# A change to a kernel

A Trainium2 kernel in raw Bass. Each change is traced through the code before it is run; then its result is given, and at the end why.

## The inputs

The reference program's inputs, by name, type and shape:

~~~text
x: float32 [64, 128, 256]
ctx_512: float32 [64, 128, 128]
fside_BxSxS_0: float32 [64, 128, 128]
L0_xattn_a_ln1_g: float32 [256]
L0_xattn_a_ln1_b: float32 [256]
L0_xattn_a_ln2_g: float32 [128]
L0_xattn_a_ln2_b: float32 [128]
L0_xattn_a_Wq: float32 [256, 256]
L0_xattn_a_bq: float32 [256]
L0_xattn_a_Wk: float32 [128, 256]
L0_xattn_a_bk: float32 [256]
L0_xattn_a_Wv: float32 [128, 256]
L0_xattn_a_bv: float32 [256]
L0_xattn_a_Wo: float32 [256, 256]
L0_xattn_a_bo: float32 [256]
L0_xattn_v_ln1_g: float32 [256]
L0_xattn_v_ln1_b: float32 [256]
L0_xattn_v_ln2_g: float32 [128]
L0_xattn_v_ln2_b: float32 [128]
L0_xattn_v_Wq: float32 [256, 256]
L0_xattn_v_bq: float32 [256]
L0_xattn_v_Wk: float32 [128, 256]
L0_xattn_v_bk: float32 [256]
L0_xattn_v_Wv: float32 [128, 256]
L0_xattn_v_bv: float32 [256]
L0_xattn_v_Wo: float32 [256, 256]
L0_xattn_v_bo: float32 [256]
L0_xattn_ln_g: float32 [256]
L0_xattn_ln_b: float32 [256]
L0_xattn_fc_W: float32 [256, 256]
L0_xattn_fc_b: float32 [256]
~~~

## The kernel

This version passes the check below. Parts that the changes do not touch are left out, as marked.

~~~python
import concourse.bass as bass
from concourse import mybir
from contextlib import ExitStack
FP32 = mybir.dt.float32
F32R = mybir.dt.float32r
ALU = mybir.AluOpType
ACT = mybir.ActivationFunctionType
AX = mybir.AxisListType
EPS = 1e-5
P = 128
WARM_UP = 24
RING = 4
def xattn_kernel(nc, x, ctx_in, fside, w_q, w_kv, w_o, fc_w, vector_cols, bias_rows, out):
    B, S, DT = x.shape
    E = w_q.shape[2]
    KT = DT // P
    KE = E // P
    PAIRS = B // 2
    SCALE = float(E) ** -0.5
    NORMS, BIASES = 8, 12
    LN1, LN2, LNF = (0, 3), (2, 5), 6
    BO, BFC = (0, 1), 2
# ... lines 23 to 27 left out
    with es:
        def sb(name, shape, dt=FP32):
            return es.enter_context(nc.sbuf_tensor(name, shape, dt))
        def pb(name):
            return es.enter_context(nc.psum_tensor(name, [P, 512], FP32))
        def sem(name):
            return es.enter_context(nc.semaphore(name))
        ident = sb("ident", [P, P])
        mean_dt = sb("mean_dt", [P, P])
# ... lines 37 to 40 left out
        cols = sb("cols", [P, 2 * NORMS + BIASES])
        shift_less_gain = sb("shift_less_gain", [P, NORMS])
        bias_cols = cols[:, 2 * NORMS:2 * NORMS + BIASES]
        rows = sb("rows", [1, 3, E])
        wq = sb("wq", [P, 2, KT, E])
        wkv = sb("wkv", [P, 2, 2, E])
        wo = sb("wo", [P, 2, KE, DT])
        wf = sb("wf", [P, KT, DT])
        gained_q = sb("gained_q", [P, 2, KT, E])
        gained_kv = sb("gained_kv", [P, 2, 2, E])
        row_sum = sb("row_sum", [P, BIASES])
        added_row = sb("added_row", [P, BIASES])
        scaled_f = sb("scaled_f", [P, KT, DT])
        f2 = sb("f2", [P, KT, DT])
        q2T = sb("q2T", [P, 2, KE, DT])
        k2T = sb("k2T", [P, 2, KE, P])
        v2T = sb("v2T", [P, 2, KE, P])
        m_hi = sb("m_hi", [P, 2, KT, P], F32R)
        m_lo = sb("m_lo", [P, 2, KT, P], F32R)
# ... lines 60 to 95 left out
        result = sb("result", [P, 2, 2, DT])
        bank_xT, bank_cT, bank_s, bank_pT = pb("bank_xT"), pb("bank_cT"), pb("bank_s"), pb("bank_pT")
        bank_ac, bank_u, bank_y, bank_f = pb("bank_ac"), pb("bank_u"), pb("bank_y"), pb("bank_f")
        ident_made, consts_made, half_made = sem("ident_made"), sem("consts_made"), sem("half_made")
        cols_in, rows_in = sem("cols_in"), sem("rows_in")
        wq_in, wkv_in, wo_in, wf_in = sem("wq_in"), sem("wkv_in"), sem("wo_in"), sem("wf_in")
        diff_made, q_gained, kv_gained = sem("diff_made"), sem("q_gained"), sem("kv_gained")
        sums_made, sums_biased, rows_made = sem("sums_made"), sem("sums_biased"), sem("rows_made")
        q_turned, k_turned, v_turned = sem("q_turned"), sem("k_turned"), sem("v_turned")
        q2T_made, k2T_made, v2T_made = sem("q2T_made"), sem("k2T_made"), sem("v2T_made")
        f_scaled, f_means_made, f_folded = sem("f_scaled"), sem("f_means_made"), sem("f_folded")
        m_made, o_made = sem("m_made"), sem("o_made")
        hi_made, lo_made = sem("hi_made"), sem("lo_made")
        loaded = [sem(f"loaded{s}") for s in range(RING)]
        stored = [sem(f"stored{s}") for s in range(2)]
# ... lines 111 to 127 left out
        def is_pair(p):
            return not isinstance(p, int) or 0 <= p < PAIRS
        def wait_pairs(eng, semaphore, count):
            if not isinstance(count, int) or count > 0:
                eng.wait_ge(semaphore, count)
        def run_periods(eng, period, behind, ahead, skip=0, before={}):
            first = behind + skip
            rounds = (PAIRS - ahead - first) // RING
            after = first + rounds * RING
            for t in range(-ahead, first):
                before.get(t, lambda: None)()
                period(t, t)
            with eng.Fori(first, after - RING + 1, RING) as base:
                for j in range(RING):
                    period(base + j, first + j)
            for t in range(after, PAIRS + behind):
                period(t, t)
        q_banks, bank_k, bank_v, bank_sums = (bank_xT, bank_pT), bank_cT, bank_s, (bank_ac, bank_y)
        bank_m, bank_o, bank_fm = bank_u, bank_y, bank_f
        QK = 4 * KE
        def row_at(i, a, e):
            return (2 * i + a) * KE + e
        block = es.enter_context(nc.Block())
        @block.sync
        def _(sp):
            sp.dma_start(cols[:, :], vector_cols).then_inc(cols_in, 16)
            sp.dma_start(wq[:, :, :, :], w_q.rearrange("a (k p) e -> p a k e", p=P)).then_inc(wq_in, 16)
            sp.dma_start(wkv[:, :, :, :], w_kv.rearrange("a i p e -> p a i e")).then_inc(wkv_in, 16)
            def load(p, s):
                wait_pairs(sp, cn_ready, p - RING + 1)
                arrived = loaded[s % RING]
                sp.dma_start(x_all[:, bass.ds(p, 1), :, :], x_pairs[bass.ds(p, 1)].rearrange("p s b d -> s p b d")).then_inc(arrived, 16)
                sp.dma_start(raw[:, s % RING, 0, :, :], c_pairs[bass.ds(p, 1)].rearrange("p s b d -> s (p b) d")).then_inc(arrived, 16)
                sp.dma_start(raw[:, s % RING, 1, :, :], f_pairs[bass.ds(p, 1)].rearrange("p s b d -> s (p b) d")).then_inc(arrived, 16)
            def period(t, s):
                if is_pair(t - 4):
                    sp.wait_ge(out_ready, t - 4 + 1)
                    sp.dma_start(out_pairs[bass.ds(t - 4, 1)].rearrange("p s b d -> s (p b) d"),
                                 result[:, s % 2, :, :]).then_inc(stored[s % 2], 16)
                if is_pair(t + 5):
                    load(t + 5, s + 5)
            def load_wo():
                sp.dma_start(wo[:, :, :, :], w_o.rearrange("a (k p) d -> p a k d", p=P)).then_inc(wo_in, 16)
            def load_wf():
                sp.dma_start(rows[:, :, :], bias_rows).then_inc(rows_in, 16)
                sp.dma_start(wf[:, :, :], fc_w.rearrange("(k p) d -> p k d", p=P)).then_inc(wf_in, 16)
            run_periods(sp, period, 4, 5, before={-3: load_wf, -2: load_wo})
            for s in range(2):
                sp.wait_ge(stored[s], 16 * (PAIRS // 2))
        @block.gpsimd
        def _(pool):
            pool.memset(ident[:, :], 0.0).then_inc(ident_made, 1)
            pool.memset(eps[:, :], EPS)
            pool.memset(one[:, :], 1.0)
            pool.memset(minus_half[:, :], -0.5).then_inc(half_made, 1)
            pool.wait_ge(ident_made, 1)
            pool.affine_select(out=ident[:, :], in_=ident[:, :], compare_op=ALU.not_equal, fill=1.0,
                               base=0, pattern=[[-1, P]], channel_multiplier=1).then_inc(ident_made, 1)
            def norm_scalars(p, mv, mv_done, var_eps, var_done, rstd, rstd_done, prod, prod_done, offset, ready):
                pool.wait_ge(mv_done, p + 1)
                rows = var_eps.shape[1]
                pool.tensor_tensor(var_eps, mv[:, :, 1], eps[:, 0:rows], ALU.add).then_inc(var_done, 1)
                pool.wait_ge(var_done, p + 1)
                pool.tensor_tensor(rstd, var_eps, minus_half[:, 0:rows], ALU.pow).then_inc(rstd_done, 1)
                pool.wait_ge(rstd_done, p + 1)
                pool.tensor_tensor(prod, mv[:, :, 0], rstd, ALU.mult).then_inc(prod_done, 1)
                pool.wait_ge(prod_done, p + 1)
                pool.tensor_tensor(offset, one[:, 0:rows], prod, ALU.subtract).then_inc(ready, 1)
            pool.wait_ge(half_made, 1)
            def period(t, s):
                if is_pair(t + 2):
                    p, w = t + 2, s % 2
                    wait_pairs(pool, xn_ready, p - 1)
                    norm_scalars(p, in_mv[:, w], in_mv_done, in_var_eps[:, w], in_var_done, in_rstd[:, w],
                                 in_rstd_done, in_mean_rstd[:, w], in_prod_done, in_offset[:, w], in_norm_ready)
                    pool.wait_ge(in_norm_ready, p + 1)
                    wait_pairs(pool, ac_done, p - 3)
                if is_pair(t - 2):
                    w = s % 2
                    norm_scalars(t - 2, y_mv[:, w], y_mv_done, y_var_eps[:, w], y_var_done, y_rstd[:, w],
                                 y_rstd_done, y_mean_rstd[:, w], y_prod_done, y_offset[:, w], y_norm_ready)
                if is_pair(t + 2):
                    w, r = s % 2, (s + 2) % RING
                    for a in range(2):
                        for b in range(2):
                            i = 2 + 2 * a + b
                            last = pool.tensor_scalar(cn[:, r, a, b, :], raw[:, r, a, b, :], in_rstd[:, w, i:i + 1],
                                                      in_offset[:, w, i:i + 1], ALU.mult, ALU.add)
                    last.then_inc(cn_ready, 1)
                if is_pair(t):
                    w = s % 2
                    pool.wait_ge(inv_ready, t + 1)
                    wait_pairs(pool, pT_done, t - 1)
                    pool.tensor_tensor(attn[:, w], exps[:, w], inv_sum[:, w].unsqueeze(2).to_broadcast([P, 4, P]),
                                       ALU.mult).then_inc(attn_ready, 1)
            run_periods(pool, period, 2, 2)
        @block.scalar
        def _(act):
            def make_q2T():
                act.wait_ge(rows_made, 1)
                for a in range(2):
                    act.wait_ge(q_turned, a + 1)
                    for e in range(KE):
                        act.activation(q2T[:, a, e, :], q_banks[a][:, e * DT:(e + 1) * DT], ACT.Identity,
                                       bias=added_row[:, row_at(0, a, e):row_at(0, a, e) + 1]).then_inc(q2T_made, 1)
            def make_v2T():
                act.wait_ge(rows_made, 2)
                act.wait_ge(v_turned, 1)
                for a in range(2):
                    for e in range(KE):
                        at = (a * KE + e) * P
                        act.activation(v2T[:, a, e, :], bank_v[:, at:at + P], ACT.Identity,
                                       bias=added_row[:, row_at(2, a, e):row_at(2, a, e) + 1]).then_inc(v2T_made, 1)
            def make_m_hi():
                act.wait_ge(m_made, 1)
                act.activation(flat(m_hi), bank_m[:, :], ACT.Copy, scale=SCALE).then_inc(hi_made, 1)
            def make_o_f_hi():
                act.wait_ge(o_made, 1)
                act.activation(flat(o_hi), bank_o[:, :], ACT.Copy).then_inc(hi_made, 1)
                act.wait_ge(f_folded, 1)
                act.activation(flat(f_hi), flat(f2), ACT.Copy).then_inc(hi_made, 1)
            def make_v2T_m_hi():
                make_v2T()
                make_m_hi()
            make_q2T()
            def period(t, s):
                w, v = s % 2, (s + 1) % 2
                if is_pair(t - 3):
                    act.wait_ge(yT_done, t - 3 + 1)
                    act.activation(flat(yT_hi[v]), bank_ac[:, :], ACT.Copy).then_inc(yhi_ready, 1)
                if is_pair(t + 1):
                    act.wait_ge(xT_done, t + 1 + 1)
                    wait_pairs(act, u_done, t + 1 - 1)
                    act.activation(flat(xT_hi[v]), bank_xT[:, :], ACT.Copy).then_inc(xhi_ready, 1)
                if is_pair(t - 1):
                    act.wait_ge(pT_done, t - 1 + 1)
                    wait_pairs(act, ac_done, t - 1 - 1)
                    act.activation(flat(attnT[:, v]), bank_pT[:, :], ACT.Copy).then_inc(attnT_ready, 1)
                if is_pair(t + 1):
                    act.wait_ge(cT_done, t + 1 + 1)
                    wait_pairs(act, s_done, t + 1 - 1)
                    act.activation(flat(cT[:, v]), bank_cT[:, :], ACT.Copy).then_inc(cT_ready, 1)
                if is_pair(t + 2):
                    act.wait_ge(in_norm_ready, t + 2 + 1)
                    wait_pairs(act, xT_done, t + 2 - 1)
                    for b in range(2):
                        last = act.activation(xn[:, w, b, :], x_all[:, bass.ds(t + 2, 1), b, :], ACT.Identity,
                                              bias=in_offset[:, w, b:b + 1], scale=in_rstd[:, w, b:b + 1])
                    last.then_inc(xn_ready, 1)
                if is_pair(t - 1):
                    act.wait_ge(ac_done, t - 1 + 1)
                    wait_pairs(act, y_done, t - 1 - 1)
                    act.activation(flat(acT_hi[v]), bank_ac[:, :], ACT.Copy).then_inc(achi_ready, 1)
                if is_pair(t):
                    act.wait_ge(max_ready, t + 1)
                    wait_pairs(act, attn_ready, t - 1)
                    for i in range(4):
                        last = act.activation(exps[:, w, i, :], bank_s[:, i * P:(i + 1) * P], ACT.Exp,
                                              bias=neg_max[:, w, i:i + 1], accum_out=exp_sum[:, w, i:i + 1])
                    last.then_inc(exp_ready, 1)
                if is_pair(t + 1):
                    act.wait_ge(u_done, t + 1 + 1)
                    wait_pairs(act, s_done, t + 1 - 1)
                    act.activation(flat(uT[:, v]), bank_u[:, :], ACT.Copy).then_inc(uT_ready, 1)
                if is_pair(t - 2):
                    act.wait_ge(y_norm_ready, t - 2 + 1)
                    for b in range(2):
                        last = act.activation(yn[:, w, b, :], y[:, (s - 2) % RING, b, :], ACT.Identity,
                                              bias=y_offset[:, w, b:b + 1], scale=y_rstd[:, w, b:b + 1])
                    last.then_inc(yn_ready, 1)
            run_periods(act, period, 3, 2, before={-1: make_v2T_m_hi, 1: make_o_f_hi})
        @block.vector
        def _(dve):
            dve.memset(mean_dt[:, :], 1.0 / DT)
            dve.memset(mean_dc[:, :], 1.0 / P).then_inc(consts_made, 1)
            dve.wait_ge(cols_in, 16)
            dve.tensor_tensor(shift_less_gain[:, :], cols[:, NORMS:2 * NORMS], cols[:, 0:NORMS],
                              ALU.subtract).then_inc(diff_made, 1)
            def added_rows(n, cs, parts):
                dve.wait_ge(sums_made, n)
                dve.tensor_tensor(row_sum[:, cs], bank_sums[n - 1][:, cs], bias_cols[:, cs], ALU.add).then_inc(sums_biased, 1)
                dve.wait_ge(sums_biased, n)
                for lo, hi, width in parts:
                    last = dve.tensor_scalar(added_row[:, lo:hi], row_sum[:, lo:hi], 1.0 / width, None, ALU.mult)
                last.then_inc(rows_made, 1)
            dve.wait_ge(wq_in, 16)
            for a in range(2):
                for k in range(KT):
                    last = dve.tensor_scalar(gained_q[:, a, k, :], wq[:, a, k, :],
                                             cols[:, LN1[a] + k:LN1[a] + k + 1], None, ALU.mult)
                last.then_inc(q_gained, 1)
            dve.wait_ge(wkv_in, 16)
            for a in range(2):
                last = dve.tensor_scalar(gained_kv[:, a], wkv[:, a], cols[:, LN2[a]:LN2[a] + 1], None, ALU.mult)
            last.then_inc(kv_gained, 1)
            def make_k2T():
                added_rows(1, slice(0, QK), ((0, QK // 2, DT), (QK // 2, QK, P)))
                dve.wait_ge(rows_made, 1)
                dve.wait_ge(k_turned, 1)
                for a in range(2):
                    for e in range(KE):
                        at = (a * KE + e) * P
                        last = dve.tensor_scalar(k2T[:, a, e, :], bank_k[:, at:at + P],
                                                 added_row[:, row_at(1, a, e):row_at(1, a, e) + 1], None, ALU.add)
                last.then_inc(k2T_made, 1)
                added_rows(2, slice(QK, BIASES), ((QK, BIASES, P),))
            def scale_f_make_m_lo():
                dve.wait_ge(wf_in, 16)
                for k in range(KT):
                    last = dve.tensor_scalar(scaled_f[:, k, :], wf[:, k, :],
                                             shift_less_gain[:, LNF + k:LNF + k + 1], None, ALU.mult)
                last.then_inc(f_scaled, 1)
                dve.wait_ge(hi_made, 1)
                dve.scalar_tensor_tensor(flat(m_lo), bank_m[:, :], SCALE, flat(m_hi).bitcast(FP32),
                                         ALU.mult, ALU.subtract).then_inc(lo_made, 1)
            def fold_f():
                dve.wait_ge(f_means_made, 1)
                for k in range(KT):
                    last = dve.scalar_tensor_tensor(f2[:, k, :], wf[:, k, :], cols[:, LNF + k:LNF + k + 1],
                                                    bank_fm[:, 0:DT], ALU.mult, ALU.add)
                last.then_inc(f_folded, 1)
            def make_o_f_lo():
                dve.wait_ge(hi_made, 2)
                dve.tensor_tensor(flat(o_lo), bank_o[:, :], flat(o_hi).bitcast(FP32), ALU.subtract).then_inc(lo_made, 1)
                dve.wait_ge(hi_made, 3)
                dve.tensor_tensor(flat(f_lo), flat(f2), flat(f_hi).bitcast(FP32), ALU.subtract).then_inc(lo_made, 1)
            def period(t, s):
                w, v, r = s % 2, (s + 1) % 2, s % RING
                if is_pair(t - 2):
                    dve.wait_ge(y_bn_done, t - 2 + 1)
                    wait_pairs(dve, y_norm_ready, t - 2 - 1)
                if is_pair(t - 4):
                    p = t - 4
                    dve.wait_ge(f_done, p + 1)
                    wait_pairs(dve, stored[w], 8 * (p - w))
                    dve.tensor_tensor(flat(result[:, w]), bank_f[:, :], flat(y[:, r]), ALU.add).then_inc(out_ready, 1)
                if is_pair(t - 2):
                    for b in range(2):
                        last = dve.bn_aggr(y_mv[:, w, b, :], y_bn[:, w, b, :])
                    last.then_inc(y_mv_done, 1)
                if is_pair(t - 3):
                    dve.wait_ge(yhi_ready, t - 3 + 1)
                    dve.tensor_tensor(flat(yT_lo[v]), bank_ac[:, :], flat(yT_hi[v]).bitcast(FP32),
                                      ALU.subtract).then_inc(ylo_ready, 1)
                if is_pair(t + 1):
                    dve.wait_ge(xhi_ready, t + 1 + 1)
                    dve.tensor_tensor(flat(xT_lo[v]), bank_xT[:, :], flat(xT_hi[v]).bitcast(FP32),
                                      ALU.subtract).then_inc(xlo_ready, 1)
                if is_pair(t):
                    dve.wait_ge(s_done, t + 1)
                    wait_pairs(dve, exp_ready, t - 1)
                    dve.tensor_reduce(neg_max[:, w], bank_s[:, :].rearrange("p (i k) -> p i k", i=4), AX.X, ALU.max,
                                      negate=True).then_inc(max_ready, 1)
                if is_pair(t + 3):
                    dve.wait_ge(loaded[(s + 3) % RING], 12 * (t + 3 - (s + 3) % RING) + 48)
                    for b in range(2):
                        dve.bn_stats(in_bn[:, v, b, :], x_all[:, bass.ds(t + 3, 1), b, :])
                if is_pair(t - 1):
                    dve.wait_ge(achi_ready, t - 1 + 1)
                    dve.tensor_tensor(flat(acT_lo[v]), bank_ac[:, :], flat(acT_hi[v]).bitcast(FP32),
                                      ALU.subtract).then_inc(aclo_ready, 1)
                if is_pair(t + 3):
                    for i in range(4):
                        last = dve.bn_stats(in_bn[:, v, 2 + i, :], raw[:, (s + 3) % RING, i // 2, i % 2, :])
                    last.then_inc(in_bn_done, 1)
                    wait_pairs(dve, in_norm_ready, t + 3 - 1)
                    dve.wait_ge(in_bn_done, t + 3 + 1)
                if is_pair(t):
                    dve.wait_ge(exp_ready, t + 1)
                    wait_pairs(dve, attn_ready, t - 1)
                    dve.reciprocal(inv_sum[:, w], exp_sum[:, w]).then_inc(inv_ready, 1)
                if is_pair(t + 3):
                    for i in range(6):
                        last = dve.bn_aggr(in_mv[:, v, i, :], in_bn[:, v, i, :])
                    last.then_inc(in_mv_done, 1)
                if is_pair(t - 1):
                    p = t - 1
                    dve.wait_ge(y_done, p + 1)
                    dve.tensor_tensor(y[:, (s - 1) % RING], bank_y[:, :].rearrange("p (b d) -> p b d", b=2),
                                      x_all[:, bass.ds(p, 1), :, :].rearrange("p o b d -> p (o b) d"),
                                      ALU.add).then_inc(y_ready, 1)
                    dve.wait_ge(y_ready, p + 1)
                    for b in range(2):
                        last = dve.bn_stats(y_bn[:, v, b, :], y[:, (s - 1) % RING, b, :])
                    last.then_inc(y_bn_done, 1)
            run_periods(dve, period, 4, 3, skip=2, before={-2: make_k2T, -1: scale_f_make_m_lo, 0: fold_f, 1: make_o_f_lo})
        @block.tensor
        def _(pe):
            pe.wait_ge(ident_made, 2)
            for _ in range(WARM_UP):
                pe.transpose(bank_f[:, 0:P], ident[:, :], ident[:, :])
            pe.wait_ge(diff_made, 1)
            pe.wait_ge(wq_in, 16)
            for a in range(2):
                for e in range(KE):
                    at = row_at(0, a, e)
                    for k in range(KT):
                        pe.matmul(bank_sums[0][:, at:at + 1], wq[:, a, k, e * P:(e + 1) * P],
                                  shift_less_gain[:, LN1[a] + k:LN1[a] + k + 1], start=(k == 0), stop=(k == KT - 1))
            for a in range(2):
                pe.wait_ge(q_gained, a + 1)
                for e in range(KE):
                    for k in range(KT):
                        at = (e * KT + k) * P
                        last = pe.transpose(q_banks[a][:, at:at + P], gained_q[:, a, k, e * P:(e + 1) * P], ident[:, :])
                last.then_inc(q_turned, 1)
            pe.wait_ge(wkv_in, 16)
            pe.wait_ge(kv_gained, 1)
            for i, (bank, done) in enumerate(((bank_k, k_turned), (bank_v, v_turned))):
                for a in range(2):
                    for e in range(KE):
                        at = row_at(1 + i, a, e)
                        last = pe.matmul(bank_sums[i][:, at:at + 1], wkv[:, a, i, e * P:(e + 1) * P],
                                         shift_less_gain[:, LN2[a]:LN2[a] + 1], start=True, stop=True)
                last.then_inc(sums_made, 1)
                for a in range(2):
                    for e in range(KE):
                        at = (a * KE + e) * P
                        last = pe.transpose(bank[:, at:at + P], gained_kv[:, a, i, e * P:(e + 1) * P], ident[:, :])
                last.then_inc(done, 1)
            pe.wait_ge(k2T_made, 1)
            for a in range(2):
                pe.wait_ge(q2T_made, KE * (a + 1))
                for k in range(KT):
                    at = (a * KT + k) * P
                    for e in range(KE):
                        last = pe.matmul(bank_m[:, at:at + P], q2T[:, a, e, k * P:(k + 1) * P], k2T[:, a, e, :],
                                         start=(e == 0), stop=(e == KE - 1))
            last.then_inc(m_made, 1)
            def make_f_means():
                pe.wait_ge(consts_made, 1)
                pe.wait_ge(rows_in, 16)
                pe.wait_ge(f_scaled, 1)
                for k in range(KT):
                    pe.matmul(bank_fm[:, 0:DT], mean_dt[:, :], scaled_f[:, k, :], start=(k == 0), stop=False)
                pe.matmul(bank_fm[:, 0:DT], mean_dt[0:1, :], rows[0:1, BFC, :], start=False,
                          stop=True).then_inc(f_means_made, 1)
            def make_o():
                pe.wait_ge(wo_in, 16)
                pe.wait_ge(v2T_made, 2 * KE)
                for a in range(2):
                    o = bank_o[:, a * DT:(a + 1) * DT]
                    for e in range(KE):
                        pe.matmul(o, v2T[:, a, e, :], wo[:, a, e, :], start=(e == 0), stop=False)
                    last = pe.matmul(o, mean_dc[0:1, :], rows[0:1, BO[a], :], start=False, stop=True)
                last.then_inc(o_made, 1)
            def period(t, s):
                w, v = s % 2, (s + 1) % 2
                if is_pair(t + 1):
# ... lines 477 to 479 left out
                    for k in range(KT):
                        for b in range(2):
                            at = (2 * k + b) * P
                            last = pe.transpose(bank_xT[:, at:at + P], xn[:, v, b, k * P:(k + 1) * P], ident[:, :])
                    last.then_inc(xT_done, 1)
                if is_pair(t - 1):
                    pe.wait_ge(attn_ready, t - 1 + 1)
                    wait_pairs(pe, attnT_ready, t - 1)
                    for i in range(4):
                        last = pe.transpose(bank_pT[:, i * P:(i + 1) * P], attn[:, v, i, :], ident[:, :])
                    last.then_inc(pT_done, 1)
                if isinstance(t, int) and t == -1:
                    make_f_means()
                if is_pair(t + 1):
                    p, r = t + 1, (s + 1) % RING
                    pe.wait_ge(cn_ready, p + 1)
                    wait_pairs(pe, cT_ready, p)
                    for a in range(2):
                        for b in range(2):
                            at = (2 * a + b) * P
                            last = pe.transpose(bank_cT[:, at:at + P], cn[:, r, a, b, :], ident[:, :])
                    last.then_inc(cT_done, 1)
                if is_pair(t):
                    pe.wait_ge(cT_ready, t + 1)
                    pe.wait_ge(uT_ready, t + 1)
                    if isinstance(t, int) and t == 0:
                        pe.wait_ge(v2T_made, 2 * KE)
                    wait_pairs(pe, exp_ready, t)
                    for a in range(2):
                        for b in range(2):
                            at = (2 * a + b) * P
                            last = pe.matmul(bank_s[:, at:at + P], uT[:, w, a, b, :], cT[:, w, a, b, :],
                                             start=True, stop=True)
                    last.then_inc(s_done, 1)
# ... lines 514 to 520 left out
                if isinstance(t, int) and t == -1:
                    pe.wait_ge(lo_made, 1)
                if is_pair(t + 1):
                    pe.wait_ge(xhi_ready, t + 1 + 1)
                    wait_pairs(pe, uT_ready, t + 1)
                    for a in range(2):
# ... lines 527 to 532 left out
                        for k in range(KT):
                            last = pe.matmul(u, m_hi[:, a, k, :], xT_lo[v][:, k, :], start=False, stop=(k == KT - 1))
                    last.then_inc(u_done, 1)
                if isinstance(t, int) and t == 1:
                    pe.wait_ge(lo_made, 3)
                if is_pair(t - 1):
                    pe.wait_ge(achi_ready, t - 1 + 1)
                    wait_pairs(pe, y_ready, t - 1)
                    for b in range(2):
                        o = bank_y[:, b * DT:(b + 1) * DT]
                        for a in range(2):
                            pe.matmul(o, acT_hi[v][:, 2 * a + b, :], o_hi[:, a, :], start=(a == 0), stop=False)
# ... lines 545 to 547 left out
                        for a in range(2):
                            last = pe.matmul(o, acT_lo[v][:, 2 * a + b, :], o_hi[:, a, :], start=False, stop=(a == 1))
                    last.then_inc(y_done, 1)
                if is_pair(t - 3):
                    pe.wait_ge(ylo_ready, t - 3 + 1)
                    wait_pairs(pe, out_ready, t - 3)
                    for b in range(2):
                        o = bank_f[:, b * DT:(b + 1) * DT]
                        for k in range(KT):
                            pe.matmul(o, yT_hi[v][:, k, b, :], f_hi[:, k, :], start=(k == 0), stop=False)
# ... lines 558 to 560 left out
                if is_pair(t - 2):
                    pe.wait_ge(yn_ready, t - 2 + 1)
                    wait_pairs(pe, aclo_ready, min(t, PAIRS) if isinstance(t, int) else t)
                    for k in range(KT):
                        for b in range(2):
                            at = (2 * k + b) * P
                            last = pe.transpose(bank_ac[:, at:at + P], yn[:, w, b, k * P:(k + 1) * P], ident[:, :])
                    last.then_inc(yT_done, 1)
            run_periods(pe, period, 3, 1, skip=1, before={0: make_o})
def flat(ap):
    ap = ap[:]
    names = " ".join("abcdef"[:len(ap.shape) - 1])
    return ap.rearrange(f"p {names} -> p ({names})") if len(ap.shape) > 2 else ap
def kernel(**inputs):
# ... lines 575 to 593 left out
    for name, a in laid.items():
        a = _np.ascontiguousarray(a)
        arrays[f"in_{name}"] = a
        args.append(nc.dram_tensor(f"in_{name}", a.shape, _mybir.dt.from_np(a.dtype), kind="ExternalInput").ap())
    shape = laid["x"].shape
    args.append(nc.dram_tensor("out_0", shape, _mybir.dt.from_np(laid["x"].dtype), kind="ExternalOutput").ap())
# ... lines 600 to 603 left out
~~~

## The check

Each version is built for the chip and then run in the instruction-level simulator with its race detector on. The run must end, and the outputs must be finite and agree with the reference within bounds. A version can fail by a data race, a semaphore race, a deadlock, NaN or inf, wrong values, a read of memory that it has not written, or a refusal by the build. The simulator fills memory that was never written with NaN and refuses most reads of bytes that still belong to an earlier tile.

## Change 1, to the kernel above

~~~diff
--- before.py
+++ after.py
@@ -8,7 +8,7 @@
 AX = mybir.AxisListType
 EPS = 1e-5
 P = 128
-WARM_UP = 24
+WARM_UP = 16
 RING = 4
 def xattn_kernel(nc, x, ctx_in, fside, w_q, w_kv, w_o, fc_w, vector_cols, bias_rows, out):
     B, S, DT = x.shape
@@ -46,10 +46,12 @@
         wkv = sb("wkv", [P, 2, 2, E])
         wo = sb("wo", [P, 2, KE, DT])
         wf = sb("wf", [P, KT, DT])
-        gained_q = sb("gained_q", [P, 2, KT, E])
-        gained_kv = sb("gained_kv", [P, 2, 2, E])
-        row_sum = sb("row_sum", [P, BIASES])
-        added_row = sb("added_row", [P, BIASES])
+        turn_q = sb("turn_q", [P, 2, KT, P + 1])
+        share_kv = sb("share_kv", [P, 2])
+        turn_kv = sb("turn_kv", [P, 2, P])
+        first_exp = sb("first_exp", [P, 1])
+        bias_share = sb("bias_share", [P, BIASES])
+        added_q = sb("added_q", [P, 2, KE])
         scaled_f = sb("scaled_f", [P, KT, DT])
         f2 = sb("f2", [P, KT, DT])
         q2T = sb("q2T", [P, 2, KE, DT])
@@ -99,8 +101,8 @@
         ident_made, consts_made, half_made = sem("ident_made"), sem("consts_made"), sem("half_made")
         cols_in, rows_in = sem("cols_in"), sem("rows_in")
         wq_in, wkv_in, wo_in, wf_in = sem("wq_in"), sem("wkv_in"), sem("wo_in"), sem("wf_in")
-        diff_made, q_gained, kv_gained = sem("diff_made"), sem("q_gained"), sem("kv_gained")
-        sums_made, sums_biased, rows_made = sem("sums_made"), sem("sums_biased"), sem("rows_made")
+        diff_made, share_made = sem("diff_made"), sem("share_made")
+        turn_q_made, turn_kv_made, added_q_made = sem("turn_q_made"), sem("turn_kv_made"), sem("added_q_made")
         q_turned, k_turned, v_turned = sem("q_turned"), sem("k_turned"), sem("v_turned")
         q2T_made, k2T_made, v2T_made = sem("q2T_made"), sem("k2T_made"), sem("v2T_made")
         f_scaled, f_means_made, f_folded = sem("f_scaled"), sem("f_means_made"), sem("f_folded")
@@ -142,17 +144,17 @@
                     period(base + j, first + j)
             for t in range(after, PAIRS + behind):
                 period(t, t)
-        q_banks, bank_k, bank_v, bank_sums = (bank_xT, bank_pT), bank_cT, bank_s, (bank_ac, bank_y)
+        q_banks, bank_k, bank_v = ((bank_xT, bank_pT), (bank_ac, bank_y)), bank_cT, bank_f
         bank_m, bank_o, bank_fm = bank_u, bank_y, bank_f
-        QK = 4 * KE
-        def row_at(i, a, e):
+        q_parts = [[q_banks[a][e][:, 0:KT * (P + 1)].rearrange("p (k n) -> p k n", k=KT) for e in range(KE)]
+                   for a in range(2)]
+        def bias_at(i, a, e):
             return (2 * i + a) * KE + e
         block = es.enter_context(nc.Block())
         @block.sync
         def _(sp):
             sp.dma_start(cols[:, :], vector_cols).then_inc(cols_in, 16)
             sp.dma_start(wq[:, :, :, :], w_q.rearrange("a (k p) e -> p a k e", p=P)).then_inc(wq_in, 16)
-            sp.dma_start(wkv[:, :, :, :], w_kv.rearrange("a i p e -> p a i e")).then_inc(wkv_in, 16)
             def load(p, s):
                 wait_pairs(sp, cn_ready, p - RING + 1)
                 arrived = loaded[s % RING]
@@ -166,12 +168,14 @@
                                  result[:, s % 2, :, :]).then_inc(stored[s % 2], 16)
                 if is_pair(t + 5):
                     load(t + 5, s + 5)
+            def load_wkv():
+                sp.dma_start(wkv[:, :, :, :], w_kv.rearrange("a i p e -> p a i e")).then_inc(wkv_in, 16)
             def load_wo():
                 sp.dma_start(wo[:, :, :, :], w_o.rearrange("a (k p) d -> p a k d", p=P)).then_inc(wo_in, 16)
             def load_wf():
                 sp.dma_start(rows[:, :, :], bias_rows).then_inc(rows_in, 16)
                 sp.dma_start(wf[:, :, :], fc_w.rearrange("(k p) d -> p k d", p=P)).then_inc(wf_in, 16)
-            run_periods(sp, period, 4, 5, before={-3: load_wf, -2: load_wo})
+            run_periods(sp, period, 4, 5, before={-4: load_wkv, -2: load_wf, -1: load_wo})
             for s in range(2):
                 sp.wait_ge(stored[s], 16 * (PAIRS // 2))
         @block.gpsimd
@@ -224,32 +228,30 @@
         @block.scalar
         def _(act):
             def make_q2T():
-                act.wait_ge(rows_made, 1)
+                act.wait_ge(q_turned, 2)
+                act.wait_ge(added_q_made, 1)
                 for a in range(2):
-                    act.wait_ge(q_turned, a + 1)
                     for e in range(KE):
-                        act.activation(q2T[:, a, e, :], q_banks[a][:, e * DT:(e + 1) * DT], ACT.Identity,
-                                       bias=added_row[:, row_at(0, a, e):row_at(0, a, e) + 1]).then_inc(q2T_made, 1)
+                        act.activation(q2T[:, a, e, :].rearrange("p (k n) -> p k n", k=KT), q_parts[a][e][:, :, 0:P],
+                                       ACT.Identity, bias=added_q[:, a, e:e + 1]).then_inc(q2T_made, 1)
+            def make_m_hi():
+                act.wait_ge(m_made, 1)
+                act.activation(flat(m_hi), bank_m[:, :], ACT.Copy, scale=SCALE).then_inc(hi_made, 1)
             def make_v2T():
-                act.wait_ge(rows_made, 2)
                 act.wait_ge(v_turned, 1)
                 for a in range(2):
                     for e in range(KE):
                         at = (a * KE + e) * P
                         act.activation(v2T[:, a, e, :], bank_v[:, at:at + P], ACT.Identity,
-                                       bias=added_row[:, row_at(2, a, e):row_at(2, a, e) + 1]).then_inc(v2T_made, 1)
-            def make_m_hi():
-                act.wait_ge(m_made, 1)
-                act.activation(flat(m_hi), bank_m[:, :], ACT.Copy, scale=SCALE).then_inc(hi_made, 1)
-            def make_o_f_hi():
+                                       bias=bias_share[:, bias_at(2, a, e):bias_at(2, a, e) + 1]).then_inc(v2T_made, 1)
+            def make_o_hi():
                 act.wait_ge(o_made, 1)
                 act.activation(flat(o_hi), bank_o[:, :], ACT.Copy).then_inc(hi_made, 1)
+            def make_f_hi():
                 act.wait_ge(f_folded, 1)
                 act.activation(flat(f_hi), flat(f2), ACT.Copy).then_inc(hi_made, 1)
-            def make_v2T_m_hi():
-                make_v2T()
-                make_m_hi()
-            make_q2T()
+            act.wait_ge(consts_made, 1)
+            act.activation(first_exp[:, :], mean_dt[:, 0:1], ACT.Exp)
             def period(t, s):
                 w, v = s % 2, (s + 1) % 2
                 if is_pair(t - 3):
@@ -259,6 +261,10 @@
                     act.wait_ge(xT_done, t + 1 + 1)
                     wait_pairs(act, u_done, t + 1 - 1)
                     act.activation(flat(xT_hi[v]), bank_xT[:, :], ACT.Copy).then_inc(xhi_ready, 1)
+                if isinstance(t, int) and t == -1:
+                    make_m_hi()
+                if isinstance(t, int) and t == 1:
+                    make_o_hi()
                 if is_pair(t - 1):
                     act.wait_ge(pT_done, t - 1 + 1)
                     wait_pairs(act, ac_done, t - 1 - 1)
@@ -295,7 +301,7 @@
                         last = act.activation(yn[:, w, b, :], y[:, (s - 2) % RING, b, :], ACT.Identity,
                                               bias=y_offset[:, w, b:b + 1], scale=y_rstd[:, w, b:b + 1])
                     last.then_inc(yn_ready, 1)
-            run_periods(act, period, 3, 2, before={-1: make_v2T_m_hi, 1: make_o_f_hi})
+            run_periods(act, period, 3, 2, before={-2: make_q2T, 1: make_v2T, 3: make_f_hi})
         @block.vector
         def _(dve):
             dve.memset(mean_dt[:, :], 1.0 / DT)
@@ -303,52 +309,59 @@
             dve.wait_ge(cols_in, 16)
             dve.tensor_tensor(shift_less_gain[:, :], cols[:, NORMS:2 * NORMS], cols[:, 0:NORMS],
                               ALU.subtract).then_inc(diff_made, 1)
-            def added_rows(n, cs, parts):
-                dve.wait_ge(sums_made, n)
-                dve.tensor_tensor(row_sum[:, cs], bank_sums[n - 1][:, cs], bias_cols[:, cs], ALU.add).then_inc(sums_biased, 1)
-                dve.wait_ge(sums_biased, n)
-                for lo, hi, width in parts:
-                    last = dve.tensor_scalar(added_row[:, lo:hi], row_sum[:, lo:hi], 1.0 / width, None, ALU.mult)
-                last.then_inc(rows_made, 1)
-            dve.wait_ge(wq_in, 16)
+            dve.wait_ge(ident_made, 2)
+            dve.wait_ge(diff_made, 1)
             for a in range(2):
                 for k in range(KT):
-                    last = dve.tensor_scalar(gained_q[:, a, k, :], wq[:, a, k, :],
-                                             cols[:, LN1[a] + k:LN1[a] + k + 1], None, ALU.mult)
-                last.then_inc(q_gained, 1)
-            dve.wait_ge(wkv_in, 16)
+                    dve.tensor_scalar(turn_q[:, a, k, 0:P], ident[:, :], cols[:, LN1[a] + k:LN1[a] + k + 1], None, ALU.mult)
+                last = dve.tensor_scalar(turn_q[:, a, :, P], shift_less_gain[:, LN1[a]:LN1[a] + KT], 1.0 / DT, None, ALU.mult)
+            last.then_inc(turn_q_made, 1)
             for a in range(2):
-                last = dve.tensor_scalar(gained_kv[:, a], wkv[:, a], cols[:, LN2[a]:LN2[a] + 1], None, ALU.mult)
-            last.then_inc(kv_gained, 1)
-            def make_k2T():
-                added_rows(1, slice(0, QK), ((0, QK // 2, DT), (QK // 2, QK, P)))
-                dve.wait_ge(rows_made, 1)
+                last = dve.tensor_scalar(share_kv[:, a:a + 1], shift_less_gain[:, LN2[a]:LN2[a] + 1], 1.0 / P, None, ALU.mult)
+            last.then_inc(share_made, 1)
+            dve.tensor_scalar(bias_share[:, 0:2 * KE], bias_cols[:, 0:2 * KE], 1.0 / DT, None, ALU.mult)
+            dve.tensor_scalar(bias_share[:, 2 * KE:], bias_cols[:, 2 * KE:], 1.0 / P, None, ALU.mult).then_inc(share_made, 1)
+            dve.wait_ge(share_made, 1)
+            for a in range(2):
+                last = dve.tensor_scalar(turn_kv[:, a, :], ident[:, :], cols[:, LN2[a]:LN2[a] + 1],
+                                         share_kv[:, a:a + 1], ALU.mult, ALU.add)
+            last.then_inc(turn_kv_made, 1)
+            def make_added_q_k2T():
+                dve.wait_ge(share_made, 2)
+                dve.wait_ge(q_turned, 2)
+                for a in range(2):
+                    for e in range(KE):
+                        last = dve.tensor_scalar(added_q[:, a, e:e + 1], q_parts[a][e][:, 0, P:P + 1],
+                                                 bias_share[:, bias_at(0, a, e):bias_at(0, a, e) + 1],
+                                                 q_parts[a][e][:, 1, P:P + 1], ALU.add, ALU.add)
+                last.then_inc(added_q_made, 1)
                 dve.wait_ge(k_turned, 1)
                 for a in range(2):
                     for e in range(KE):
                         at = (a * KE + e) * P
                         last = dve.tensor_scalar(k2T[:, a, e, :], bank_k[:, at:at + P],
-                                                 added_row[:, row_at(1, a, e):row_at(1, a, e) + 1], None, ALU.add)
+                                                 bias_share[:, bias_at(1, a, e):bias_at(1, a, e) + 1], None, ALU.add)
                 last.then_inc(k2T_made, 1)
-                added_rows(2, slice(QK, BIASES), ((QK, BIASES, P),))
-            def scale_f_make_m_lo():
+            def make_m_lo():
+                dve.wait_ge(hi_made, 1)
+                dve.scalar_tensor_tensor(flat(m_lo), bank_m[:, :], SCALE, flat(m_hi).bitcast(FP32),
+                                         ALU.mult, ALU.subtract).then_inc(lo_made, 1)
+            def scale_f():
                 dve.wait_ge(wf_in, 16)
                 for k in range(KT):
                     last = dve.tensor_scalar(scaled_f[:, k, :], wf[:, k, :],
                                              shift_less_gain[:, LNF + k:LNF + k + 1], None, ALU.mult)
                 last.then_inc(f_scaled, 1)
-                dve.wait_ge(hi_made, 1)
-                dve.scalar_tensor_tensor(flat(m_lo), bank_m[:, :], SCALE, flat(m_hi).bitcast(FP32),
-                                         ALU.mult, ALU.subtract).then_inc(lo_made, 1)
             def fold_f():
                 dve.wait_ge(f_means_made, 1)
                 for k in range(KT):
                     last = dve.scalar_tensor_tensor(f2[:, k, :], wf[:, k, :], cols[:, LNF + k:LNF + k + 1],
                                                     bank_fm[:, 0:DT], ALU.mult, ALU.add)
                 last.then_inc(f_folded, 1)
-            def make_o_f_lo():
+            def make_o_lo():
                 dve.wait_ge(hi_made, 2)
                 dve.tensor_tensor(flat(o_lo), bank_o[:, :], flat(o_hi).bitcast(FP32), ALU.subtract).then_inc(lo_made, 1)
+            def make_f_lo():
                 dve.wait_ge(hi_made, 3)
                 dve.tensor_tensor(flat(f_lo), flat(f2), flat(f_hi).bitcast(FP32), ALU.subtract).then_inc(lo_made, 1)
             def period(t, s):
@@ -373,11 +386,17 @@
                     dve.wait_ge(xhi_ready, t + 1 + 1)
                     dve.tensor_tensor(flat(xT_lo[v]), bank_xT[:, :], flat(xT_hi[v]).bitcast(FP32),
                                       ALU.subtract).then_inc(xlo_ready, 1)
+                if isinstance(t, int) and t == -1:
+                    make_m_lo()
+                if isinstance(t, int) and t == 1:
+                    make_o_lo()
                 if is_pair(t):
                     dve.wait_ge(s_done, t + 1)
                     wait_pairs(dve, exp_ready, t - 1)
                     dve.tensor_reduce(neg_max[:, w], bank_s[:, :].rearrange("p (i k) -> p i k", i=4), AX.X, ALU.max,
                                       negate=True).then_inc(max_ready, 1)
+                if isinstance(t, int) and t == 3:
+                    make_f_lo()
                 if is_pair(t + 3):
                     dve.wait_ge(loaded[(s + 3) % RING], 12 * (t + 3 - (s + 3) % RING) + 48)
                     for b in range(2):
@@ -410,41 +429,30 @@
                     for b in range(2):
                         last = dve.bn_stats(y_bn[:, v, b, :], y[:, (s - 1) % RING, b, :])
                     last.then_inc(y_bn_done, 1)
-            run_periods(dve, period, 4, 3, skip=2, before={-2: make_k2T, -1: scale_f_make_m_lo, 0: fold_f, 1: make_o_f_lo})
+            run_periods(dve, period, 4, 3, skip=2, before={-2: make_added_q_k2T, 1: scale_f, 3: fold_f})
         @block.tensor
         def _(pe):
             pe.wait_ge(ident_made, 2)
             for _ in range(WARM_UP):
                 pe.transpose(bank_f[:, 0:P], ident[:, :], ident[:, :])
-            pe.wait_ge(diff_made, 1)
+            pe.wait_ge(turn_q_made, 1)
             pe.wait_ge(wq_in, 16)
             for a in range(2):
                 for e in range(KE):
-                    at = row_at(0, a, e)
                     for k in range(KT):
-                        pe.matmul(bank_sums[0][:, at:at + 1], wq[:, a, k, e * P:(e + 1) * P],
-                                  shift_less_gain[:, LN1[a] + k:LN1[a] + k + 1], start=(k == 0), stop=(k == KT - 1))
-            for a in range(2):
-                pe.wait_ge(q_gained, a + 1)
-                for e in range(KE):
-                    for k in range(KT):
-                        at = (e * KT + k) * P
-                        last = pe.transpose(q_banks[a][:, at:at + P], gained_q[:, a, k, e * P:(e + 1) * P], ident[:, :])
+                        last = pe.matmul(q_parts[a][e][:, k, :], wq[:, a, k, e * P:(e + 1) * P], turn_q[:, a, k, :],
+                                         start=True, stop=True)
                 last.then_inc(q_turned, 1)
-            pe.wait_ge(wkv_in, 16)
-            pe.wait_ge(kv_gained, 1)
-            for i, (bank, done) in enumerate(((bank_k, k_turned), (bank_v, v_turned))):
-                for a in range(2):
-                    for e in range(KE):
-                        at = row_at(1 + i, a, e)
-                        last = pe.matmul(bank_sums[i][:, at:at + 1], wkv[:, a, i, e * P:(e + 1) * P],
-                                         shift_less_gain[:, LN2[a]:LN2[a] + 1], start=True, stop=True)
-                last.then_inc(sums_made, 1)
+            def turn(i, bank, done):
                 for a in range(2):
                     for e in range(KE):
                         at = (a * KE + e) * P
-                        last = pe.transpose(bank[:, at:at + P], gained_kv[:, a, i, e * P:(e + 1) * P], ident[:, :])
+                        last = pe.matmul(bank[:, at:at + P], wkv[:, a, i, e * P:(e + 1) * P], turn_kv[:, a, :],
+                                         start=True, stop=True)
                 last.then_inc(done, 1)
+            pe.wait_ge(turn_kv_made, 1)
+            pe.wait_ge(wkv_in, 16)
+            turn(0, bank_k, k_turned)
             pe.wait_ge(k2T_made, 1)
             for a in range(2):
                 pe.wait_ge(q2T_made, KE * (a + 1))
@@ -482,14 +490,16 @@
                             at = (2 * k + b) * P
                             last = pe.transpose(bank_xT[:, at:at + P], xn[:, v, b, k * P:(k + 1) * P], ident[:, :])
                     last.then_inc(xT_done, 1)
+                if isinstance(t, int) and t == 1:
+                    make_o()
+                if isinstance(t, int) and t == 2:
+                    make_f_means()
                 if is_pair(t - 1):
                     pe.wait_ge(attn_ready, t - 1 + 1)
                     wait_pairs(pe, attnT_ready, t - 1)
                     for i in range(4):
                         last = pe.transpose(bank_pT[:, i * P:(i + 1) * P], attn[:, v, i, :], ident[:, :])
                     last.then_inc(pT_done, 1)
-                if isinstance(t, int) and t == -1:
-                    make_f_means()
                 if is_pair(t + 1):
                     p, r = t + 1, (s + 1) % RING
                     pe.wait_ge(cn_ready, p + 1)
@@ -502,8 +512,6 @@
                 if is_pair(t):
                     pe.wait_ge(cT_ready, t + 1)
                     pe.wait_ge(uT_ready, t + 1)
-                    if isinstance(t, int) and t == 0:
-                        pe.wait_ge(v2T_made, 2 * KE)
                     wait_pairs(pe, exp_ready, t)
                     for a in range(2):
                         for b in range(2):
@@ -534,7 +542,7 @@
                             last = pe.matmul(u, m_hi[:, a, k, :], xT_lo[v][:, k, :], start=False, stop=(k == KT - 1))
                     last.then_inc(u_done, 1)
                 if isinstance(t, int) and t == 1:
-                    pe.wait_ge(lo_made, 3)
+                    pe.wait_ge(lo_made, 2)
                 if is_pair(t - 1):
                     pe.wait_ge(achi_ready, t - 1 + 1)
                     wait_pairs(pe, y_ready, t - 1)
@@ -548,6 +556,8 @@
                         for a in range(2):
                             last = pe.matmul(o, acT_lo[v][:, 2 * a + b, :], o_hi[:, a, :], start=False, stop=(a == 1))
                     last.then_inc(y_done, 1)
+                if isinstance(t, int) and t == 3:
+                    pe.wait_ge(lo_made, 3)
                 if is_pair(t - 3):
                     pe.wait_ge(ylo_ready, t - 3 + 1)
                     wait_pairs(pe, out_ready, t - 3)
@@ -566,7 +576,7 @@
                             at = (2 * k + b) * P
                             last = pe.transpose(bank_ac[:, at:at + P], yn[:, w, b, k * P:(k + 1) * P], ident[:, :])
                     last.then_inc(yT_done, 1)
-            run_periods(pe, period, 3, 1, skip=1, before={0: make_o})
+            run_periods(pe, period, 3, 1, skip=1, before={0: lambda: turn(1, bank_v, v_turned)})
 def flat(ap):
     ap = ap[:]
     names = " ".join("abcdef"[:len(ap.shape) - 1])
~~~

### Trace

1. Diff in order:
   - `WARM_UP` goes from 24 to 16.
   - SBUF: `gained_q`, `gained_kv`, `row_sum` and `added_row` go. `turn_q`, `share_kv`, `turn_kv`, `first_exp`, `bias_share` and `added_q` come.
   - Semaphores: `q_gained`, `kv_gained`, `sums_made`, `sums_biased` and `rows_made` go. `share_made`, `turn_q_made`, `turn_kv_made` and `added_q_made` come.
   - Banks: q now uses `bank_xT`, `bank_pT`, `bank_ac` and `bank_y`. `bank_v` becomes `bank_f`, and `bank_sums` goes. `q_parts` and `bias_at` are new.
   - sync: the `wkv` load moves to t=-4, `wf` to -2, `wo` to -1.
   - scalar: `make_q2T` before t=-2, m_hi inside t=-1, v2T before 1, o_hi inside 1, `make_f_hi` under key 3, and a first Exp.
   - vector: new prologue; `make_added_q_k2T` at -2, m_lo inside -1, `scale_f` at 1, o_lo inside 1, `fold_f` at 3, f_lo inside 3.
   - tensor: matmuls replace transposes. v is turned before t=0, make_o runs inside 1, make_f_means inside 2, and the `lo_made` waits become 2 at t=1 and 3 at t=3.

2. Shapes. `BIASES` = 12 = 6*KE gives KE=2, and two halves of DT in a 512-column bank give DT=256, KT=2. Each `q_parts[a][e]` is 2*129 = 258 fp32 columns, 1032 bytes of a 2048-byte bank. The second matmul starts at byte 516, 4-byte aligned. Both have `start=True` on disjoint columns. The Trainium skill's PSUM page says the first-matmul flag clears bits, not data, so the k=0 half survives. SBUF shrinks: gained_q and gained_kv together took 8192 bytes per partition, while turn_q takes 2064 and turn_kv 1024.

3. Values. `turn_q[:, a, k, 0:P]` is ident times gain, so the product is the gained transpose. Column P is diff/DT, giving the k share of the row sum. `added_q` = share(k=0) + bias/DT + share(k=1), which equals the old (sum+bias)/DT. `turn_kv` = ident*gain + diff/P gives the transpose plus sum/P, and `bias_share` from column 4 on is bias/P. The values agree.

4. Is the `added_q` instruction legal with two PSUM operands? One is the tensor input `q_parts[a][e][:, 0, P:P + 1]`, the other a [P,1] pointer scalar. Pointer scalars do not count toward the one PSUM tensor input, and both scalars are fp32. Legal by that rule.

5. Vector prologue waits. `ident_made` 2 covers ident and `diff_made` 1 covers shift_less_gain, both before turn_q. `share_made` rises to 1 after share_kv and to 2 after the second bias_share. The wait for 1 precedes turn_kv, the wait for 2 precedes added_q. `cols_in` 16 comes before all reads of cols. The first Exp waits `consts_made` 1, whose increment follows the mean_dt memset on the vector queue; `first_exp` is read by nobody.

6. Banks at startup. PE waits `k2T_made` 1 and `q2T_made` 2 then 4 before leaving the prologue. ACT's q2T waits `added_q_made`, so vector reads of q_parts are finished too. The four q banks are therefore free when period -1 reuses bank_xT, and later bank_pT, bank_ac and bank_y. bank_cT was read for k2T, covered by `k2T_made`.

7. bank_f: warm-up and turn(1) are both PE. v2T is read by ACT before t=1; PE's make_o at t=1 waits `v2T_made` 4, so make_f_means at t=2 writes a free bank. fold_f reads it under `f_means_made`; the pair-0 f matmuls at t=3 come after the wait `lo_made` 3, downstream of the fold.

8. bank_u: m is read by m_hi and m_lo. At t=-1 PE waits `lo_made` 1 before the first u matmul. m_hi sits after xT_hi(0), which needs only `xT_done` 1, issued by PE earlier in that period. No cycle.

9. Are all `before` hooks actually called? `run_periods` calls `before.get(t, ...)()` only in `for t in range(-ahead, first)`, with `first = behind + skip`. The `Fori` body and the tail loop never consult `before`.
   - sync: behind 4, ahead 5: t=-5..3. Keys -4, -2, -1 are called.
   - vector: behind 4, skip 2, ahead 3: t=-3..5. Keys -2, 1, 3 are called, and the in-period t==3 is an int.
   - tensor: behind 3, skip 1, ahead 1: t=-1..3. Key 0 is called; the t==1, 2 and 3 branches are emitted.
   - scalar: `run_periods(act, period, 3, 2, before={-2: make_q2T, 1: make_v2T, 3: make_f_hi})`, skip 0: first=3, t=-2..2. Keys -2 and 1 are called. Key 3 is outside the range, for any PAIRS.

10. Could `make_f_hi` be emitted elsewhere? The scalar period has branches only for t == -1 (`make_m_hi`) and t == 1 (`make_o_hi`). The old version had f_hi inside `make_o_f_hi` at key 1, within -2..2; that combined call is removed. So `flat(f_hi)` is never written by ACT and its `hi_made` increment does not exist.

11. Count `hi_made`: m_hi gives 1, o_hi gives 2, and nothing gives 3. Vector at t=3 executes `make_f_lo`: `dve.wait_ge(hi_made, 3)`. It stays at 2 and the vector queue stops there. `lo_made` reaches 1 (m_lo) and 2 (o_lo); the third increment is behind the stopped wait. PE at t=3 meets `pe.wait_ge(lo_made, 3)` and stops as well.

12. Does anything fail before that? Vector's fold_f before t=3 waits f_means from PE t=2; PE there waits `f_scaled`, made before vector t=1, and `rows_in`, loaded at sync t=-2. make_o waits `wo_in`, loaded at -1, and `v2T_made` 4 from ACT before t=1, fed by `v_turned` from PE before t=0. o_hi and o_lo at t=1 bring `lo_made` to 2, which PE's t=1 wait needs. This part progresses to t=3. PE does not read the unwritten f_hi, since its f matmuls are behind the `lo_made` 3 wait.

13. Weighing: steps 2 to 8 and 12 show a sound startup order. The certain fault is the dropped hook under key 3 on the scalar engine: `hi_made` tops out at 2, vector waits for 3 and PE waits for `lo_made` 3, on every schedule. ACT, gpsimd and sync then run out of pairs to handle, and `stored` never reaches its final count. The forecast is a deadlock.

Verdict before the run: it deadlocks (chance of passing: 3 in 100).

### Result

The version deadlocked.

~~~text
DeadlockException: Deadlock detected!
simulate(): machine quiescent with 30 timeline(s) still parked — deadlock:
  core 0 I-1101: parked on SemWait { wait: SyncWait { sync_type: semaphore, id: 125, ant_name: Some("hi_made"), wait_mode: sem_ge_imm, wait_value: Some(3), wait_reg: None }, receive_overhead_ns: 7 }
  core 0 I-1992: parked on SemWait { wait: SyncWait { sync_type: semaphore, id: 167, ant_name: Some("aclo_ready"), wait_mode: sem_ge_imm, wait_value: Some(3), wait_reg: None }, receive_overhead_ns: 29 }
[cut]
~~~

## Why change 1 failed

Another version passed the same check. Against the failing version:

~~~diff
--- before.py
+++ after.py
@@ -301,7 +301,9 @@
                         last = act.activation(yn[:, w, b, :], y[:, (s - 2) % RING, b, :], ACT.Identity,
                                               bias=y_offset[:, w, b:b + 1], scale=y_rstd[:, w, b:b + 1])
                     last.then_inc(yn_ready, 1)
-            run_periods(act, period, 3, 2, before={-2: make_q2T, 1: make_v2T, 3: make_f_hi})
+                if isinstance(t, int) and t == 2:
+                    make_f_hi()
+            run_periods(act, period, 3, 2, before={-2: make_q2T, 1: make_v2T})
         @block.vector
         def _(dve):
             dve.memset(mean_dt[:, :], 1.0 / DT)
~~~

The message reports a wait for `hi_made` at 3, which only `dve.wait_ge(hi_made, 3)` in `make_f_lo` asks for. The rule comes from the code: `run_periods` consults `before` only in `for t in range(-ahead, first)`. For the scalar engine, `run_periods(act, period, 3, 2, ...)` gives first = 3 and t = -2 to 2, so the key in `3: make_f_hi` is never looked up and its instructions are never emitted. `make_m_hi` and `make_o_hi` raise `hi_made` to 2. Vector stops inside its period 3, before it produces `aclo_ready` for pair 2. That fits the second parked wait, `aclo_ready` at 3, likely the tensor engine's in its left-out lines among the `bank_y` matmuls.

The repair deletes the dead key and calls `make_f_hi()` at the end of the scalar period under `t == 2`, a static trip. Vector reaches `fold_f` after its own period 2, which needs nothing behind that point on the scalar queue, so `f_folded` arrives and `hi_made` reaches 3. The added call cures the fault and restores the missing write of `f_hi`; deleting the dead key changes nothing that is emitted.

A chip would hang as well (not run): the hang notes of the Trainium skill name unsatisfiable semaphore waits as a usual cause. In the passing kernel, key 1 with `make_o_f_hi` lay inside the range.

The trace in hindsight. The cause is right; steps 9 to 11 decided it. Part of step 11 is false: "PE at t=3 meets `pe.wait_ge(lo_made, 3)` and stops as well". That line follows the pair-2 y matmuls, whose `acT_lo` operand Vector never makes, since `make_f_lo` precedes it; the message shows `aclo_ready` at 3, so PE likely parks earlier, in left-out lines. Step 13 repeats this with "PE waits for `lo_made` 3", and its "run out of pairs to handle" is wrong: the engines stop on unmet waits, as Vector's and PE's later increments are missing. Its "sound startup order" also leaves one read undiscussed: `make_o`, now at t=1, reads `rows`, but in the printed lines PE first waits for `rows_in` in `make_f_means` at t=2. The repaired version passed the check: by the DMA page of the Trainium skill each SDMA engine's increment lands only after that engine's earlier writes, so `wo_in` at 16, from a later 128-partition load on the same queue that uses all 16 engines, also shows that `rows` has landed. The pass of the repaired version settles, for the simulator, the operand forms, values and bank reuse of steps 2 to 8.

To carry over. When setup work is moved to another key of a per-period hook table, compute each engine's range of static periods and check that the key lies in it, then count the increments that remain against the highest wait.
